# A change to a kernel

A Trainium2 kernel in raw Bass. Each change is traced through the code before it is run; then its result is given, and at the end why.

## The inputs

From the reference program:

~~~python
kernel_name = 'mk_early_fusion_d1_tok_img2048_r4_0b6e7c'
~~~

The reference program's inputs, by name, type and shape:

~~~text
x: float32 [8, 256, 64, 2]
txt: float32 [8, 128, 512]
L0_tok_log_dt: float32 [256]
L0_tok_B_ri: float32 [256, 64, 2]
L0_tok_inv_A_real: float32 [256, 64]
L0_tok_A_imag: float32 [256, 64]
L0_attn_Wq: float32 [512, 512]
L0_attn_Wk: float32 [128, 512]
L0_attn_Wv: float32 [128, 512]
L0_attn_Wo: float32 [512, 512]
L0_ffn_gate_w: float32 [64, 512]
L0_ffn_w_gate: float32 [64, 512, 352]
L0_ffn_w_up: float32 [64, 512, 352]
L0_ffn_w_down: float32 [64, 352, 512]
L0_ffn_sw_gate: float32 [512, 704]
L0_ffn_sw_up: float32 [512, 704]
L0_ffn_sw_down: float32 [704, 512]
~~~

## The kernel

This version passes the check below. Parts that the changes do not touch are left out, as marked.

~~~python
from contextlib import ExitStack
import numpy as np
import concourse.bass as bass
from concourse import mybir
F32 = mybir.dt.float32
F32R = mybir.dt.float32r
BF16 = mybir.dt.bfloat16
U32 = mybir.dt.uint32
ALU = mybir.AluOpType
ACT = mybir.ActivationFunctionType
AX = mybir.AxisListType
P = 128
WxT_SIZE = 6144
ARENA = 28544
LATE = 10752
EARLY = 2
SHARED_UNITS = 15
class Arena:
    def __init__(self, nc, name, tensor, base):
        self.nc, self.name, self.tensor, self.base, self.views = nc, name, tensor, base, 0
    def view(self, offset, dims, dtype):
        assert offset + int(np.prod(dims)) <= self.tensor.shape[1]
# ... lines 23 to 25 left out
def part(arena, offset, dims, dtype=F32):
    return arena.view(offset, dims, dtype)
class Shared:
    def __init__(self, arena, D, IS, SEQ):
# ... lines 30 to 39 left out
        assert n >= 17792
        self.d_raw = part(arena, n, [2, self.SC, D])
        self.d = part(arena, n, [2, self.SC, D], F32R)
        assert n + 2 * self.SC * D <= 25472
# ... lines 44 to 48 left out
        assert self.NT == 3 and 2 * self.SC + self.NT == SHARED_UNITS and n + 2 * SEQ <= 28160
    def into_hidden(self, T, out, c, g):
        last = 3 * self.KC - 1
        for n in range(last + 1):
            k, (xa, wa) = n // 3, ((0, 0), (0, 1), (1, 0))[n % 3]
            m = T.matmul(out, self.gu[:, wa, g, k, self.SO[c]:self.SO[c] + self.SW[c]], self.x2[:, xa, k, :],
                         start=(n == 0), stop=(n == last))
        return m
    def out_of_hidden(self, T, out, s):
        last = 3 * self.SC - 1
        for n in range(last + 1):
            c, (xa, wa) = n // 3, ((0, 0), (0, 1), (1, 0))[n % 3]
            m = T.matmul(out, self.h[0:self.SW[c], xa, c, s * P:(s + 1) * P], self.d[0:self.SW[c], wa, c, :],
                         start=(n == 0), stop=(n == last))
        return m
class Late:
    def __init__(self, arena, KC, D, E, SEQ, CAP, I):
        self.arena = arena
# ... lines 67 to 75 left out
        self.after = n
        self.ident = part(arena, n + 192, [P])
# ... lines 78 to 86 left out
    I = w_down.shape[1]
# ... lines 88 to 92 left out
def state_space_phase(nc, x, log_dt, B_ri, inv_A_real, A_imag, ident_in, h_dram, bulk, arena, late,
                      Wq, Wk, Wv, Wo, gate_w, WxT, WoT, gwT):
    CH, H, N, _ = x.shape
    NA, STEP = h_dram.shape[1], h_dram.shape[3]
    HALF = H // 2
    CHUNK = 16
    NCHUNK = HALF // CHUNK
    QCH = 2 * CHUNK
    CA = CH * NA
    with ExitStack() as ctx:
        def sb(name, shape, dt=F32):
            return ctx.enter_context(nc.sbuf_tensor(name, shape, dt))
        def ps(name, shape, dt=F32):
            return ctx.enter_context(nc.psum_tensor(name, shape, dt))
        def sem(name):
            return ctx.enter_context(nc.semaphore(name))
        C = sb("ss_C", [P, CH, 2, N, 2])
        Bn = sb("ss_B", [P, 2, N, 2])
        ar = sb("ss_ar", [P, 2, N])
        ai = sb("ss_ai", [P, 2, N])
        dt = sb("ss_dt", [P, 2])
        ident = sb("ss_ident", [P, P])[:]
# ... lines 115 to 123 left out
        Qm = part(arena, first, [2, HALF, STEP])
        e = part(arena, first + 2 * HALF * STEP, [4, CH, HALF])
        zp = part(arena, first + 2 * HALF * STEP + 4 * CH * HALF, [5, 2, HALF])
        zgT = part(arena, first + 2 * HALF * STEP + (4 * CH + 10) * HALF, [4, HALF])
        E = part(late.arena, 4096 + 2 * HALF * NA, [2, CH, HALF])
        wt = sb("ss_wt", [P, 2, HALF])
        Za = part(late.arena, 4096, [2, HALF, NA])
        squares = sb("ss_squares", [P, 2 * HALF * STEP // 8])
        squares16 = squares[:].rearrange("p (r h b) -> p r h b", r=2, h=HALF)
# ... lines 133 to 139 stand in the diff
        weights = [(wm, o) for wm in (Wq, Wk, Wv, Wo) for o in range(wm.shape[0] // P)]
        NW = len(weights)
        NX = NW - Wo.shape[0] // P
        rows = bulk[:, 0:NW * D].rearrange("p (n d) -> p n d", n=NW)
        grow = bulk[0:NE, NW * D:(NW + 1) * D]
        minus_zi = C[:].rearrange("p c s n r -> p (c s n r)")[:, 0:HALF * NA].rearrange("p (h a) -> p h a", h=HALF)
        factor = (Za[:, 0], Za[:, 1], minus_zi)
        minus_one = part(arena, ARENA - P, [P], F32R)
        def halves(n):
            if n < NX:
                return [WxT[:, r, :, n * P:(n + 1) * P] for r in range(2)]
            return [WoT[:, r, :, (n - NX) * P:(n - NX + 1) * P] for r in range(2)]
        psT = ps("ss_psT", [P, 5, 4, P])
# ... lines 153 to 159 stand in the diff
        e_read = sem("ss_e_read")
        p_ready = sem("ss_p_ready")
        q_ready = sem("ss_q_ready")
# ... lines 163 to 169 stand in the diff
        w_turned = sem("ss_w_turned")
        w_left = sem("ss_w_left")
        minus_ready = sem("ss_minus_ready")
# ... lines 173 to 209 stand in the diff
                nc.scalar.activation(halves(n)[1], turned_bank(2), ACT.Copy).then_inc(w_lo_done, 1)
            for n in range(NW):
                act.wait_ge(w_turned, n + 1)
                nc.scalar.activation(halves(n)[0], turned_bank(n % 2), ACT.Copy).then_inc(w_hi_done, 1)
                if n >= 1:
                    weights_low(n - 1)
            act.wait_ge(w_turned, NW + 1)
# ... lines 217 to 222 stand in the diff
            m.then_inc(q_squared, 1)
            act.wait_ge(q_half, 2)
            def last_squares(q):
                hs = slice(q * QCH, (q + 1) * QCH)
                for r in range(2):
                    m = nc.scalar.activation(squares32[:, q % 2, r], Qm[:, r, hs, STEP // 4:STEP // 2], ACT.Square)
                m.then_inc(q_squared, 1)
            last_squares(0)
# ... lines 231 to 242 stand in the diff
        @block.vector
        def _(dve):
            chain = [0]
            def link(ins):
                chain[0] += 1
                ins.then_inc(dve_step, 1)
                dve.wait_ge(dve_step, chain[0])
            V = nc.vector
# ... lines 251 to 256 stand in the diff
                link(V.tensor_scalar(xi[:, s], ai[:, s], dt[:, s:s + 1], 0.5, ALU.mult, ALU.mult))
            V.tensor_scalar(dr[:], xr[:], -1.0, 1.0, ALU.mult, ALU.add)
            V.tensor_tensor(t1[:], xr[:], xr[:], ALU.mult)
            link(V.tensor_tensor(t2[:], xi[:], xi[:], ALU.mult))
            link(V.tensor_tensor(inv[:], dr[:], dr[:], ALU.mult))
            link(V.tensor_tensor(inv[:], inv[:], t2[:], ALU.add))
            link(V.reciprocal(inv[:], inv[:]))
            link(V.tensor_tensor(t1[:], t1[:], t2[:], ALU.add))
            link(V.tensor_scalar(t1[:], t1[:], -1.0, 1.0, ALU.mult, ALU.add))
            V.tensor_tensor(zg[:, 0], t1[:], inv[:], ALU.mult)
# ... lines 267 to 272 stand in the diff
            link(V.tensor_tensor(xr[:], Bn[:, :, :, 1], dr[:], ALU.mult))
            V.tensor_tensor(t1[:], t1[:], t2[:], ALU.subtract)
            link(V.tensor_tensor(t3[:], t3[:], xr[:], ALU.add))
            V.tensor_tensor(zg[:, 2], t1[:], inv[:], ALU.mult)
            V.tensor_tensor(zg[:, 3], t3[:], inv[:], ALU.mult).then_inc(zg_ready, 1)
            dve.wait_ge(turned, 1)
            link(V.tensor_copy(zgT, psT[:, 0]))
            dve.wait_ge(turned, 2)
            Cr = psT[:, 1:3].rearrange("p u v h -> p (u v) h")
            Ci = psT[:, 3:5].rearrange("p u v h -> p (u v) h")
            g = [zgT[:, 2 + r:3 + r, :].to_broadcast([P, CH, HALF]) for r in range(2)]
# ... lines 284 to 296 left out
            for r in range(2):
                V.tensor_copy(Qm[:, r, :, 1], power[0][r])
            for i in range(5):
                squared(power[i + 1][0], power[i + 1][1], power[i][0], power[i][1])
            squared(Za[:, 0, :, 1], Za[:, 1, :, 1], power[5][0], power[5][1])
            n = 2
            while n < NA:
                squared(Za[:, 0, :, n], Za[:, 1, :, n], Za[:, 0, :, n // 2], Za[:, 1, :, n // 2])
                m = n - 1
                u = [Za[:, r, :, n:n + 1].to_broadcast([P, HALF, m]) for r in range(2)]
                v = [Za[:, r, :, 1:n] for r in range(2)]
                o = [Za[:, r, :, n + 1:2 * n] for r in range(2)]
                t = [bt[:, j * 1024:j * 1024 + HALF * m].rearrange("p (h a) -> p h a", a=m) for j in range(2)]
                V.tensor_tensor(o[0], u[0], v[0], ALU.mult)
                V.tensor_tensor(t[0], u[1], v[1], ALU.mult)
                V.tensor_tensor(o[1], u[0], v[1], ALU.mult)
                link(V.tensor_tensor(t[1], u[1], v[0], ALU.mult))
# ... lines 314 to 319 stand in the diff
                zb = [a[:, hs].rearrange("p (h a) -> p h a", a=1).to_broadcast([P, nh, count]) for a in z]
                a = [Qm[:, r, hs, old] for r in range(2)]
                o = [Qm[:, r, hs, new] for r in range(2)]
                V.tensor_tensor(o[0], a[0], zb[0], ALU.mult)
                V.tensor_tensor(t[0], a[1], zb[1], ALU.mult)
                V.tensor_tensor(o[1], a[0], zb[1], ALU.mult)
                link(V.tensor_tensor(t[1], a[1], zb[0], ALU.mult))
                return o, t
# ... lines 328 to 330 left out
            def even_powers(squared, hs, n):
                a = [Qm[:, r, hs, n // 2:n] for r in range(2)]
                o = [Qm[:, r, hs, n:2 * n:2] for r in range(2)]
                V.tensor_tensor(o[0], squared[:, 0], squared[:, 1], ALU.subtract)
                V.scalar_tensor_tensor(out=o[1], in0=a[0], scalar=2.0, in1=a[1], op0=ALU.mult, op1=ALU.mult)
            every = slice(0, HALF)
            for i in range(1, 4):
                n = 2 ** i
                m = link(sums(*products(every, slice(0, n), slice(n, 2 * n), power[i], n)))
            dve.sem_inc(q_half, 1)
            n = STEP // 4
            odd = products(every, slice(1, n, 2), slice(n + 1, 2 * n, 2), power[4], n // 2)
            sums(*odd)
            dve.wait_ge(q_squared, 1)
            even_powers(squares16, every, n)
            dve.drain()
            dve.sem_inc(q_half, 1)
            def basis(q):
                hs = slice(q * QCH, (q + 1) * QCH)
                n = STEP // 2
                wait(dve, q_ready, q)
                odd = products(hs, slice(1, n, 2), slice(n + 1, 2 * n, 2), power[5], n // 2)
# ... lines 353 to 376 stand in the diff
                                    ident)
            m.then_inc(e_read, 1)
            pe.wait_ge(zg_ready, 1)
            for j in range(4):
                m = T.transpose(psT[:, 0, j, :], zg[:, j].rearrange("p s n -> p (s n)"), ident)
            m.then_inc(turned, 2)
            pe.wait_ge(w_loaded, 16 * (NW + 1))
            pe.wait_ge(minus_ready, 1)
            def weights_left(n):
                pe.wait_ge(w_hi_done, n + 1)
                wait(pe, w_lo_done, n)
                for k in range(KC):
                    ks = slice(k * P, (k + 1) * P)
                    T.matmul(psK[:, 2, ks], rows[:, n, ks], ident, start=True, stop=False)
                    m = T.matmul(psK[:, 2, ks], minus_one, halves(n)[0][:, k, :], start=False, stop=True)
                m.then_inc(w_left, 1)
            for n in range(NW + 1):
                wait(pe, w_hi_done, n - 1)
                for k in range(KC):
                    ks = slice(k * P, (k + 1) * P)
                    if n < NW:
                        m = T.transpose(psK[:, n % 2, ks], rows[:, n, ks], ident)
                    else:
                        m = T.transpose(psK[:, n % 2, k * NE:(k + 1) * NE], grow[:, ks], ident[0:NE, 0:NE])
                m.then_inc(w_turned, 1)
                if n >= 1:
                    weights_left(n - 1)
            pe.wait_ge(w_hi_done, NW + 1)
            pe.wait_ge(w_lo_done, NW)
# ... lines 406 to 424 stand in the diff
    inv = (np.float32(1.0) / np.float32(10000.0) ** (np.arange(0, HD, 2, dtype=np.float32) / np.float32(HD))).astype(np.float32)
    f = np.arange(SEQ, dtype=np.float32)[:, None] * inv[None]
    emb = np.concatenate([f, f], axis=-1)
    sign = np.where(np.arange(HD) < HD // 2, -1.0, 1.0).astype(np.float32)
    tiles = lambda a: np.ascontiguousarray(a.reshape(NT, P, HD).transpose(1, 0, 2))
    t = np.arange(P)
    return {
        "cos": tiles(np.cos(emb).astype(np.float32)),
        "sin": tiles(np.sin(emb).astype(np.float32) * sign),
        "ident": np.eye(P, dtype=np.float32),
        "upper": np.stack([(t[:, None] < t[None]).astype(np.float32), np.ones((P, P), np.float32)], axis=1),
# ... lines 436 to 444 left out
def wait_apart(engine, semaphore, value, carrier):
# ... lines 446 to 448 left out
    engine.sem_inc(carrier, 1)
def attention_phase(nc, h_dram, txt, tabs, WxT, WoT, gwT, acc, xrow, x2T_dram, slot_table, consts, bulk,
                    arena, experts, shared, staged, added, late, rows_in, staged1):
    (cos_in, sin_in, ident_in, upper_in, tok_in, slot_in) = tabs
    B, NA, S0, STEP = h_dram.shape
    D = NA * STEP
# ... lines 455 to 457 left out
    NH, NKV, HD = 16, 4, 32
# ... lines 459 to 466 left out
    with ExitStack() as ctx:
        def sb(name, shape, dt=F32):
            return ctx.enter_context(nc.sbuf_tensor(name, shape, dt))
        def sem(name):
            return ctx.enter_context(nc.semaphore("at_" + name))
        ident = late.ident
        ones = sb("at_ones", [P, HD])
        upper = sb("at_upper", [P, 2, P], BF16)
        cos = sb("at_cos", [P, NT, HD])[:]
        sin = sb("at_sin", [P, NT, HD])[:]
# ... lines 477 to 490 left out
        oTs = part(late.arena, 4096, [2, KC, SEQ], F32R)
# ... lines 492 to 495 left out
        qb = part(late.arena, 7168, [REP, SEQ], BF16)
        kb = part(late.arena, 7936, [NKV, SEQ], BF16)
# ... lines 498 to 505 left out
        x2_rows = part(late.arena, 8704, [NT, D + E])
# ... lines 507 to 515 left out
        es = part(late.arena, late.after, [NT, E])
# ... lines 517 to 523 left out
        pos = es
        over = lg[:]
        start = nc.sbuf_base
        hv = sb("at_hv", [P, NT * TOPK, E])
        threes = nc.alloc_sbuf_tensor_at("at_threes", [P, NT, TOPK // 2, E], BF16, offset=start)[:]
        sf = sb("at_sf", [P, NT * TOPK])
        si = sb("at_si", [P, 2, NT * TOPK], U32)
        tokf = sb("at_tokf", [P, NT])
# ... lines 532 to 537 stand in the diff
        q_ready, kv_ready, rope_q, rope_k = sem("q_ready"), sem("kv_ready"), sem("rope_q"), sem("rope_k")
        rope_add, v_copied = sem("rope_add"), sem("v_copied")
        heads_turned, qhi_ready, qlo_ready, qb_ready = sem("heads_turned"), sem("qhi_ready"), sem("qlo_ready"), sem("qb_ready")
        stacked = [sem(f"stacked{i}") for i in range(2)]
        raw_scores, max_ready = sem("raw_scores"), sem("max_ready")
        mrow_ready = sem("mrow_ready")
        scores_ready, probs_ready = sem("scores_ready"), sem("probs_ready")
        sums_done, pv_done = sem("sums_done"), sem("pv_done")
# ... lines 546 to 563 left out
        SC, SW = shared.SC, shared.SW
# ... lines 565 to 582 left out
        RAW_FROM = NH // 2
# ... lines 584 to 609 left out
        SCATTERS = NT * TOPK
        SCATTERED_LAST = 10
        @block.sync
        def _(sp):
            def rows_in(dst, b, done):
                for s in range(S0 // P):
                    sp.dma_start(dst[:, s, :].rearrange("p (a d) -> p a d", a=NA),
                                 h_dram[b, :, s * P:(s + 1) * P, :].rearrange("a p d -> p a d")).then_inc(done, 16)
                sp.dma_start(dst[:, S0 // P:NT, :], txt[b].rearrange("(s p) d -> p s d", p=P)).then_inc(done, 16)
            def stack(half):
                for g in (2 * half, 2 * half + 1):
                    rows = slice(HD * g, HD * (g + 1))
                    heads = slice(REP * g, REP * (g + 1))
# ... lines 623 to 628 left out
            def stack_max(half):
                heads = slice(half * NH // 2, (half + 1) * NH // 2)
# ... lines 631 to 645 left out
                sp.wait_ge(x2T_ready, KC * (d + 1))
                sp.dma_start(x2T_dram[d], x2T[:]).then_inc(x2T_stored, 16)
            def store_rows(d):
                sp.wait_ge(score_rows, d + 1)
                sp.dma_start(xrow[d * SEQ:(d + 1) * SEQ, :].rearrange("(s p) d -> p s d", p=P), x2_of(d))\
                    .then_inc(x2_stored, 16)
            def store_sums(c):
                sp.wait_ge(h2_ready, NT * (c + 1))
# ... lines 654 to 660 stand in the diff
            sp.dma_start(xrow[B * SEQ:B * SEQ + CAP, :], x2_rows[0:CAP, 0, :]).then_inc(pads_in, 16)
            sp.dma_start(acc[B * SEQ:B * SEQ + CAP, :], x2_rows[0:CAP, 0, 0:D]).then_inc(pads_in, 16)
            for b in ITERATIONS:
                nxt, main, prev, prev2, prev3 = flags(b)
                a, c, d, e = b + 1, b - 1, b - 2, b - 3
                if main:
                    wait(sp, scores_ready, NH * b)
                    stack(1)
# ... lines 669 to 712 left out
            load_gate_up(sp, late.gu, w_gate, w_up, 1, staged1)
            load_down(sp, late.d, w_down, 1, staged1)
# ... lines 715 to 717 left out
                sp.wait_ge(done, 16 * SCATTERS * B // 2)
            with nc.allow_non_contiguous_dma(reason="one word for each slot"):
                sp.dma_start(late.gather, slot_table.rearrange("(q c) a -> c (q a)", c=P)).then_inc(table_in, 16)
                sp.dma_start(late.scatter, slot_table.rearrange("(e c) a -> c (e a)", c=CAP)).then_inc(table_in, 16)
            for i in range(2, EARLY + 1):
                shared_rows_in(i)
            for done in (h2_stored, x2_stored, x2T_stored):
                sp.wait_ge(done, 16 * B)
# ... lines 726 to 733 stand in the diff
                    k, (xa, wa) = n // 3, ((0, 0), (0, 1), (1, 0))[n % 3]
                    m = T.matmul(out, xs[:, xa, k, x_cols], ws[:, wa, k, w_cols], start=(n == 0),
                                 stop=(n == 3 * KC - 1))
                return m
            def scores(b, h):
                if h in (0, NH // 2):
                    pe.wait_ge(stacked[2 * h // NH], STACK * (b + 1))
                wait(pe, probs_ready, NH * b + h)
                for kt in range(NT):
                    m = T.matmul(ps[:, kt, 0:SEQ], QT[:, NH + h // REP, kt * P:(kt + 1) * P], QT[:, h, :],
                                 start=True, stop=True)
                m.then_inc(scores_ready, 1)
            def values(G, q):
# ... lines 747 to 757 left out
                for j in range(REP):
                    w = ones[:, :] if sums else vv[:, b % 3, kt, HD * g:HD * (g + 1)]
                    m = T.matmul(ps[HD * j:HD * (j + 1), 3 + sums, 0:SEQ], w, PT[:, (REP * G + j) % RING, kt, :],
# ... lines 761 to 765 left out
            def raw(a, u):
# ... lines 767 to 772 left out
                T.matmul(ps[:, raw_bank(a, u), 0:SEQ], qb[:, r, s * P:(s + 1) * P], kb[:, g, :],
                         start=True, stop=True).then_inc(raw_scores, 1)
            def turn_x(a, k):
# ... lines 776 to 780 left out
                for s in range(NT):
                    m = T.transpose(ps[:, 5 + k % 2, s * P:(s + 1) * P], xn[:, s, k * P:(k + 1) * P], ident)
                m.then_inc(x_turned, 1)
            def project_q(a, s):
# ... lines 785 to 787 left out
                product(ps[:, 5, 0:NH * HD], xT, slice(s * P, (s + 1) * P), WxT, slice(0, NH * HD)).then_inc(q_ready, 1)
            def project_kv(a, s):
                wait(pe, rope_k, NT * a + s)
                wait(pe, v_copied, NT * a + s)
                product(ps[:, 6, 0:2 * NKV * HD], xT, slice(s * P, (s + 1) * P), WxT,
                        slice(NH * HD, (NH + 2 * NKV) * HD)).then_inc(kv_ready, 1)
            def turn_heads(a, i):
# ... lines 795 to 804 left out
                for s in range(NT):
                    m = T.transpose(ps[:, 5 + i % 3, s * P:(s + 1) * P], r1[:, s, r, :], ident)
                m.then_inc(heads_turned, 1)
            def project_out(c, i, bank=7):
# ... lines 809 to 816 left out
                m = product(ps[:, bank, :], oTs, slice(s * P, (s + 1) * P), WoT, slice(0, D),
# ... lines 818 to 820 left out
            def turn_x2(c, k, banks=(7,)):
# ... lines 822 to 826 left out
                for s in range(NT):
                    m = T.transpose(ps[:, banks[k % n], s * P:(s + 1) * P], x2_of(c)[:, s, k * P:(k + 1) * P], ident)
                m.then_inc(x2_turned, 1)
            def logits(d, bank=7):
                pe.wait_ge(x2T_ready, KC * (d + 1))
                for s in range(NT):
                    for k in range(KC):
                        m = T.matmul(ps[:, bank, s * E:(s + 1) * E], x2T[:, k, s * P:(s + 1) * P], gwT[:, k, :],
                                     start=(k == 0), stop=(k == KC - 1))
# ... lines 836 to 841 stand in the diff
                        m = T.matmul(ps[:, 7, 256 + s * E:256 + (s + 1) * E], upper[:, 0 if q == s else 1, :],
                                     mask[:, q, :], start=(q == 0), stop=(q == min(s, NT - 1)))
                m.then_inc(pos_ready, 1)
            def shared_unit(u):
                i, j = divmod(u, SHARED_UNITS)
                if j < 2 * SC:
                    c, g = divmod(j, 2)
                    N = SC * i + c
# ... lines 850 to 860 left out
                    shared.into_hidden(T, ps[0:SW[c], gate_bank(i, c) + g, 0:SEQ], c, g)\
# ... lines 862 to 872 left out
                shared.out_of_hidden(T, ps[:, out_bank(s), :], s).then_inc(s_down_done, 1)
# ... lines 874 to 940 left out
            turn_x2(B - 1, 3, (0, 1))
            shared_unit(6)
            logits(B - 1, 0)
            for u in range(7, 10):
                shared_unit(u)
            places(B - 1)
            for u in range(10, SHARED_UNITS * EARLY):
                shared_unit(u)
# ... lines 949 to 957 stand in the diff
                             scale=rstd[:, s:s + 1]).then_inc(xn_ready, 1)
            def exponentials(b, n):
                N = NH * b + n
                if N >= RING:
                    act.wait_ge(pv_done, N // REP - 1)
                act.wait_ge(scores_ready, N + 1)
                A.activation(PT[:, N % RING, :, :], ps[:, 0:NT, 0:SEQ], ACT.Exp, scale=float(HD) ** -0.5)\
                    .then_inc(probs_ready, 1)
            def bf16_heads(a, i):
                r = (REP, 0, 1, 2, 3)[i]
                act.wait_ge(qhi_ready, NTILE * a + i + 1)
                if r < REP:
                    A.activation(qb[:, r, :], qhi[:, r, :].bitcast(F32), ACT.Copy).then_inc(qb_ready, 1)
                    return
                for g in range(NKV):
                    rows = slice(HD * g, HD * (g + 1))
                    m = A.activation(kb[rows, g, :], qhi[rows, REP, :].bitcast(F32), ACT.Copy)
                m.then_inc(qb_ready, 1)
            def x2_copied(d, k, bank=7):
                act.wait_ge(x2_turned, KC * d + k + 1)
                wait(act, x2T_stored, 16 * d)
                A.activation(x2T[:, k, :], ps[:, bank, 0:SEQ], ACT.Copy).then_inc(x2T_ready, 1)
            def logits_copied(d, bank=7):
# ... lines 981 to 983 left out
                A.activation(lg[:], ps[:, bank, 0:NT * E].rearrange("p (s e) -> p s e", s=NT), ACT.Copy)\
                    .then_inc(lg_copied, 1)
            def gate_exponentials(d):
                act.wait_ge(gmax_ready, d + 1)
                wait(act, score_rows, d)
                for s in range(NT):
                    A.activation(es[:, s, :], lg[:, s, :], ACT.Exp, bias=nm[:, s:s + 1],
                                 accum_out=ssum[:, s:s + 1]).then_inc(gexp_ready, 1)
            def normalised2(d):
# ... lines 993 to 998 left out
                for s in range(NT):
                    A.activation(x2_of(d)[:, s, 0:D], hr[:, s, :], ACT.Identity, bias=shift2[:, s:s + 1],
                                 scale=rstd2[:, s:s + 1]).then_inc(x2_ready, 1)
            def shared_rows_hi(i):
                act.wait_ge(x2_in, 16 * (i + 1))
                A.activation(shared.x2[:, 0], shared.x2_raw[:, 1], ACT.Copy).then_inc(x2hi_ready, 1)
            def silu_shared(i, c):
# ... lines 1006 to 1008 left out
                A.activation(shared.sil[0:SW[c], :], ps[0:SW[c], gate_bank(i, c), 0:SEQ], ACT.Silu)\
                    .then_inc(s_silu_done, 1)
            def hi_shared(i, c):
# ... lines 1012 to 1014 left out
                A.activation(shared.h[0:SW[c], 0, c, :], shared.sh[0:SW[c], c % 2, :], ACT.Copy).then_inc(s_hi_done, 1)
            def out_hi(G):
                act.wait_ge(o_ready, G + 1)
                wait(act, proj_done, NT * (G // NKV))
                A.activation(oTs[:, 0, G % NKV, :], oT[:, G % NKV, :], ACT.Copy).then_inc(ohi_ready, 1)
            def weights_hi(m):
                raw, hi, lo = piece(m)
                act.wait_ge(w_staged[min(m // KC, 2)], 16 * SC if m >= 2 * KC else 16)
# ... lines 1023 to 1028 stand in the diff
                for n in range(NH):
                    if main:
                        exponentials(b, n)
                    if nxt and n - 1 in KV_SLOT:
                        s = KV_SLOT[n - 1]
                        act.wait_ge(kv_ready, NT * a + s + 1)
                        act.wait_ge(rope_k, NT * a + s + 1)
                        if s == 0:
                            wait(act, pv_done, NKV * (a - 2))
                        A.activation(vv[:, a % 3, s, :], ps[:, 6, P:2 * P], ACT.Copy).then_inc(v_copied, 1)
                    if nxt and n in BF16_SLOT:
                        bf16_heads(a, BF16_SLOT[n])
                    if nxt and n == 0:
                        for k in range(KC):
                            act.wait_ge(x_turned, KC * a + k + 1)
                            A.activation(xT[:, 0, k, :], ps[:, 5 + k % 2, 0:SEQ], ACT.Copy).then_inc(xhi_ready, 1)
# ... lines 1045 to 1053 left out
                    if nxt and n == 7:
                        for i in range(NTILE):
# ... lines 1056 to 1058 left out
                            A.activation(qhi[:, (REP, 0, 1, 2, 3)[i], :], ps[:, 5 + i % 3, 0:SEQ], ACT.Copy)\
# ... lines 1060 to 1109 left out
            shared_rows_hi(EARLY)
        @block.vector
        def _(dve):
            V = nc.vector
            V.memset(mhalf[:], -0.5)
            V.memset(base[:], 0.0)
            V.memset(maxes, 0.0)
            V.memset(kb, 0.0)
# ... lines 1118 to 1124 stand in the diff
                steps[step] += 1
                ins.then_inc(step, 1)
                dve.wait_ge(step, steps[step])
            def statistics(a):
                dve.wait_ge(a_in, 16 * 3 * (a + 1))
                for s in range(NT):
                    ins = V.bn_stats(bn[:, s, :], xn[:, s, :])
                link(ins, stats_step)
# ... lines 1133 to 1143 left out
            def rope(a, s, bank, heads, ready, used):
# ... lines 1145 to 1150 left out
                tiles = slice(0, REP) if heads == NH else slice(REP, NTILE)
# ... lines 1152 to 1157 left out
                V.tensor_tensor(o1, x, table(cos, slice(0, HD)), ALU.mult)
                V.tensor_tensor(o2[:, :, :, 0:half], x[:, :, :, half:HD], table(sin, slice(0, half)), ALU.mult)
                V.tensor_tensor(o2[:, :, :, half:HD], x[:, :, :, 0:half], table(sin, slice(half, HD)), ALU.mult)\
# ... lines 1161 to 1210 left out
            def routing(d, n):
# ... lines 1212 to 1239 left out
                if n == 6:
# ... lines 1241 to 1246 left out
                    dve.sem_inc(pos_read, 1)
            def slots(e):
# ... lines 1249 to 1253 left out
                link(V.tensor_scalar(tokf[:], tokf[:], float(SEQ), None, ALU.add), route_step)
                dve.sem_inc(slots_ready, 1)
            def shared_rows_lo(i):
                dve.wait_ge(x2hi_ready, i + 1)
                V.tensor_tensor(shared.x2[:, 1], shared.x2_raw[:, 1], shared.x2[:, 0].bitcast(F32), ALU.subtract)\
                    .then_inc(x2lo_ready, 1)
            def weights_lo(m):
                raw, hi, lo = piece(m)
# ... lines 1262 to 1267 stand in the diff
                for n in range(NH):
                    of, units = raw_units(b, n)
                    for u in units[0:2]:
                        row_maximum(of, u)
                    if n % REP == 0:
                        divide(NKV * b + n // REP - 2)
                    if prev and n in RESIDUAL_SLOT:
                        residual(c, RESIDUAL_SLOT[n])
# ... lines 1276 to 1372 left out
        def _(pool):
# ... lines 1374 to 1390 left out
            def places(d):
# ... lines 1392 to 1396 left out
                for s in range(NT):
                    ks = slice(s * TOPK, (s + 1) * TOPK)
# ... lines 1399 to 1406 left out
            def scatter(e, first, last):
                pool.wait_ge(slots_ready, e + 1)
                for m in range(first, last):
# ... lines 1410 to 1412 left out
            def add_shared(i):
                pool.wait_ge(so_ready, NT * (i + 1))
                pool.wait_ge(h2_stored, 16 * (B - 1))
                for half in range(2):
                    cols = slice(half * D // 2, (half + 1) * D // 2)
# ... lines 1418 to 1421 left out
            for b in ITERATIONS:
                nxt, main, prev, prev2, prev3 = flags(b)
                a, c, d, e = b + 1, b - 1, b - 2, b - 3
                for n in range(NH):
# ... lines 1426 to 1436 left out
                    if prev3 and b < B - 1 and n >= RAW_FROM:
                        first = SCATTERS * (n - RAW_FROM) // (NH - RAW_FROM)
                        last = SCATTERS * (n - RAW_FROM + 1) // (NH - RAW_FROM)
                        for m in range(first, last):
# ... lines 1441 to 1461 left out
            for p in range(2):
                G.indirect_dma_start(late.rows[:, p, :], None, xrow,
                                     bass.IndirectOffsetOnAxis(ap=late.gather[:, p:p + 1], axis=0))\
                    .then_inc(rows_in[p], 16)
def shared_chunks(IS):
    SC = (IS + P - 1) // P
    SW = [IS // SC + (1 if c < IS % SC else 0) for c in range(SC)]
    return SC, SW, [sum(SW[:c]) for c in range(SC)]
def experts_phase(nc, acc, xrow, x2T_dram, slot_table, w_gate, w_up, w_down, bulk, shared, staged, added,
                  late, rows_in, staged1):
    E, D, I = w_gate.shape
    NSEQ, _, KC, SEQ = x2T_dram.shape
    CAP = slot_table.shape[0] // E
    T = NSEQ * SEQ
# ... lines 1476 to 1479 left out
    SC, SW = shared.SC, shared.SW
# ... lines 1481 to 1485 left out
    for u in range(UNITS):
        n = max(0, (u - AHEAD) * (PAIRS - 1) * GAPS // (UNITS - AHEAD))
        unit_body.append(n // GAPS if u >= AHEAD else -1)
        if u >= AHEAD:
            assert (n // GAPS, n % GAPS) not in gap_units
# ... lines 1491 to 1500 left out
    with ExitStack() as ctx:
        def sb(name, shape, dt=F32):
            return ctx.enter_context(nc.sbuf_tensor(name, shape, dt))
        def sem(name):
            return ctx.enter_context(nc.semaphore(name))
        ident, gather_all, scatter_all, xg = late.ident, late.gather, late.scatter, late.rows
        bulk_gu, bulk_d = pair_places(bulk, KC, I, IC, D)
        wgu = [bulk_gu, late.gu]
        wd = [bulk_d, late.d]
# ... lines 1510 to 1516 left out
        ps = ctx.enter_context(nc.psum_tensor("mo_ps", [P, 8, 512], F32))
# ... lines 1518 to 1561 left out
        def _(pe):
# ... lines 1563 to 1592 left out
            for p in range(PAIRS):
# ... lines 1594 to 1597 left out
                for k in range(KC):
                    m = M.transpose(ps[:, 0, k * P:(k + 1) * P], xg[:, p % 3, k:D:KC], ident)
# ... lines 1600 to 1613 left out
                for c in range(IC):
                    m = M.transpose(ps[0:IW[c], 3, c * P:(c + 1) * P], hm[:, c * P:c * P + IW[c]], ident)
# ... lines 1616 to 1626 left out
        def _(act):
            A = nc.scalar
            def split_x2(i):
                act.wait_ge(x2_in, 16 * (i - EARLY))
                A.activation(shared.x2[:, 0], shared.x2_raw[:, 1], ACT.Copy).then_inc(x2hi_ready, 1)
            def after_unit(u):
# ... lines 1633 to 1635 left out
                if step < 2 * SC and g == 0:
                    act.wait_ge(s_gate_done, n + 1)
                    wait(act, s_mult_done, n)
                    A.activation(shared.sil[0:SW[c], :], ps[0:SW[c], gate_bank(c), 0:SEQ], ACT.Silu)\
                        .then_inc(s_silu_done, 1)
                if step < 2 * SC and g == 1:
# ... lines 1642 to 1644 left out
                    A.activation(shared.h[0:SW[c], 0, c, :], shared.sh[0:SW[c], c % 2, :], ACT.Copy)\
# ... lines 1646 to 1650 left out
            for p in range(PAIRS):
# ... lines 1652 to 1655 left out
                A.activation(sil[:], ps[:, 1, 0:I], ACT.Silu).then_inc(silu_done, 1)
# ... lines 1657 to 1662 left out
                A.activation(y[:, p % 2, 0, :], ps[0:CAP, 4, :], ACT.Copy).then_inc(ya_ready, 1)
        @block.vector
        def _(dve):
# ... lines 1666 to 1695 left out
            def after_unit(u, multiplied=False):
# ... lines 1697 to 1699 left out
                if is_up(u):
                    if not multiplied:
# ... lines 1702 to 1712 left out
            for p in range(PAIRS):
# ... lines 1714 to 1731 left out
                after_unit(gap_units.get((p, 1)), multiplied=True)
# ... lines 1733 to 1738 left out
        def _(pool):
            G = nc.gpsimd
            def add_pair(p):
                for e in range(2):
                    for half in range(2):
                        cols = slice(half * D // 2, (half + 1) * D // 2)
# ... lines 1745 to 1748 left out
            def add_shared(i):
                wait(pool, so_ready, NT * (i - EARLY + 1))
                for half in range(2):
                    cols = slice(half * D // 2, (half + 1) * D // 2)
# ... lines 1753 to 1775 left out
def build(nc, a, out):
# ... lines 1777 to 1782 left out
    STEP = 64
    h = nc.dram_tensor("tokens_h", (B, D // STEP, S0, STEP), F32).ap()
# ... lines 1785 to 1788 left out
    with ExitStack() as outer:
        bulk = outer.enter_context(nc.sbuf_tensor("bulk", [P, 2 * 4 * (SEQ // P) * SEQ], F32))
        start = nc.sbuf_base
        assert start % 32 == 0
        arena = Arena(nc, "arena", outer.enter_context(nc.sbuf_tensor("arena", [P, ARENA], F32)), start)
        start = nc.sbuf_base
        assert start % 32 == 0
        late = Late(Arena(nc, "late", outer.enter_context(nc.sbuf_tensor("late", [P, LATE], F32)), start),
# ... lines 1797 to 1803 left out
        with ExitStack() as ctx:
            NX = sum(a["L0_attn_W" + w].shape[0] for w in "qkv")
            assert 2 * KC * NX == WxT_SIZE
            WxT = part(arena, 0, [2, KC, NX], F32R)
            WoT = part(late.arena, 0, [2, KC, D], F32R)
            gwT = ctx.enter_context(nc.sbuf_tensor("gwT", [P, KC, E], F32))
            state_space_phase(nc, a["x"], *[a["L0_tok_" + w] for w in ("log_dt", "B_ri", "inv_A_real", "A_imag")],
                              a["ident"], h, bulk, arena, late, *[a["L0_attn_W" + w] for w in "qkvo"], a["L0_ffn_gate_w"],
                              WxT, WoT, gwT)
            attention_phase(nc, h, a["txt"], [a[w] for w in ("cos", "sin", "ident", "upper", "tok", "slot")],
                            WxT, WoT, gwT, out, xrow, x2T, table, a["empty"], bulk,
                            arena, experts + shared, places, staged, added, late, rows_in, staged1)
        experts_phase(nc, out, xrow, x2T, table, *experts, bulk, places, staged, added, late, rows_in, staged1)
# ... lines 1817 to 1833 left out
~~~

## The check

Each version is built for the chip and then run in the instruction-level simulator with its race detector on. The run must end, and the outputs must be finite and agree with the reference within bounds. A version can fail by a data race, a semaphore race, a deadlock, NaN or inf, wrong values, a read of memory that it has not written, or a refusal by the build. The simulator fills memory that was never written with NaN and refuses most reads of bytes that still belong to an earlier tile.

## Change 1, to the kernel above

~~~diff
--- before.py
+++ after.py
@@ -133,7 +133,8 @@
         squares32 = squares[:].rearrange("p (j r h b) -> p j r h b", j=2, r=2, h=QCH)
         bt = e.rearrange("p t c h -> p (t c h)")
         Pm = bulk[:, 0:8 * CHUNK * CA].rearrange("p (j t h q) -> p j t h q", j=2, t=4, h=CHUNK)
-        out = part(late.arena, 4096 + 2 * HALF * (NA + CH), [2, CHUNK, STEP])
+        HPB = CHUNK // 2
+        out = part(late.arena, 4096 + 2 * HALF * (NA + CH), [2, 2, HPB, STEP])
         D = Wq.shape[1]
         KC = D // P
         NE = gate_w.shape[0]
@@ -153,7 +154,8 @@
         psK = ps("ss_psK", [P, 3, 512])
         def turned_bank(n):
             return psK[:, n, :].rearrange("p (k o) -> p k o", k=KC)
-        loaded = sem("ss_loaded")
+        rates_in, b_in, x_in = sem("ss_rates_in"), sem("ss_b_in"), sem("ss_x_in")
+        za_ready, minus_zi_ready = sem("ss_za_ready"), sem("ss_minus_zi_ready")
         exps = sem("ss_exps")
         zg_ready = sem("ss_zg_ready")
         turned = sem("ss_turned")
@@ -163,7 +165,7 @@
         q_half = sem("ss_q_half")
         q_squared = sem("ss_q_squared")
         multiplied = sem("ss_multiplied")
-        evacuated = sem("ss_evacuated")
+        evacuated = [sem(f"ss_evacuated{s}") for s in range(2)]
         stored = [sem(f"ss_stored{j}") for j in range(2)]
         dve_step = sem("ss_dve_step")
         w_loaded = sem("ss_w_loaded")
@@ -173,37 +175,40 @@
         w_hi_done = sem("ss_w_hi_done")
         w_lo_done = sem("ss_w_lo_done")
         block = ctx.enter_context(nc.Block())
-        HPB = 512 // STEP
-        NBANK = CHUNK // HPB
+        assert HPB * STEP == 512 and 2 * CA == P
+        def result_bank(k, s):
+            return psK[:, s, :] if k % 2 == 0 else psT[:, 1 + s].rearrange("p v h -> p (v h)")
         @block.sync
         def _(sp):
-            sp.dma_start(ar[:], inv_A_real.rearrange("(s p) n -> p s n", p=P)).then_inc(loaded, 16)
-            sp.dma_start(ai[:], A_imag.rearrange("(s p) n -> p s n", p=P)).then_inc(loaded, 16)
             with nc.allow_non_contiguous_dma(reason="256 values of log_dt"):
-                sp.dma_start(dt[:], log_dt.rearrange("(s p) -> p s", p=P)).then_inc(loaded, 16)
+                sp.dma_start(dt[:], log_dt.rearrange("(s p) -> p s", p=P)).then_inc(rates_in, 16)
+            sp.dma_start(ar[:], inv_A_real.rearrange("(s p) n -> p s n", p=P)).then_inc(rates_in, 16)
+            sp.dma_start(ai[:], A_imag.rearrange("(s p) n -> p s n", p=P)).then_inc(rates_in, 16)
             sp.dma_start(Bn[:].rearrange("p s n r -> p s (n r)"),
-                         B_ri.rearrange("(s p) n r -> p s (n r)", p=P)).then_inc(loaded, 16)
-            sp.dma_start(ident, ident_in).then_inc(loaded, 16)
+                         B_ri.rearrange("(s p) n r -> p s (n r)", p=P)).then_inc(b_in, 16)
+            sp.dma_start(ident, ident_in).then_inc(x_in, 16)
             for s in range(2):
                 sp.dma_start(C[:, :, s].rearrange("p c n r -> p c (n r)"),
-                             x[:, s * P:(s + 1) * P].rearrange("c p n r -> p c (n r)")).then_inc(loaded, 16)
+                             x[:, s * P:(s + 1) * P].rearrange("c p n r -> p c (n r)")).then_inc(x_in, 16)
             for n, (wm, o) in enumerate(weights):
                 sp.dma_start(rows[:, n], wm[o * P:(o + 1) * P, :]).then_inc(w_loaded, 16)
             sp.dma_start(grow, gate_w).then_inc(w_loaded, 16)
             for k in range(NCHUNK):
-                sp.wait_ge(evacuated, NBANK * (k + 1))
                 for s in range(2):
-                    h0 = s * HALF + k * CHUNK
-                    sp.dma_start(h_dram[:, :, h0:h0 + CHUNK, :].rearrange("c a h b -> (c a) (h b)"),
-                                 out[s * CA:(s + 1) * CA, k % 2].rearrange("p h b -> p (h b)"))\
-                        .then_inc(stored[k % 2], 16)
+                    sp.wait_ge(evacuated[s], k + 1)
+                    for g in range(2):
+                        h0 = s * HALF + k * CHUNK + g * HPB
+                        sp.dma_start(h_dram[:, :, h0:h0 + HPB, :].rearrange("c a h b -> (c a) (h b)"),
+                                     out[g * CA:(g + 1) * CA, k % 2, s].rearrange("p h b -> p (h b)"))\
+                            .then_inc(stored[k % 2], 16)
             for j in range(2):
-                sp.wait_ge(stored[j], 16 * 2 * NCHUNK // 2)
+                sp.wait_ge(stored[j], 16 * 4 * NCHUNK // 2)
         @block.scalar
         def _(act):
-            act.wait_ge(loaded, 16 * 7)
+            act.wait_ge(rates_in, 16 * 3)
+            nc.scalar.activation(dt[:], dt[:], ACT.Exp).then_inc(exps, 1)
             nc.scalar.activation(ar[:], ar[:], ACT.Exp).then_inc(exps, 1)
-            nc.scalar.activation(dt[:], dt[:], ACT.Exp).then_inc(exps, 1)
+            act.wait_ge(x_in, 16 * 3)
             nc.scalar.activation(minus_one, ident, ACT.Copy, scale=-1.0).then_inc(minus_ready, 1)
             def weights_low(n):
                 act.wait_ge(w_left, n + 1)
@@ -217,6 +222,9 @@
             nc.scalar.activation(gwT[:], psK[:, NW % 2, 0:KC * NE].rearrange("p (k e) -> p k e", k=KC), ACT.Copy)\
                 .then_inc(w_hi_done, 1)
             weights_low(NW - 1)
+            act.wait_ge(e_read, 1)
+            act.wait_ge(za_ready, 1)
+            nc.scalar.activation(minus_zi, Za[:, 1], ACT.Copy, scale=-1.0).then_inc(minus_zi_ready, 1)
             act.wait_ge(q_half, 1)
             for r in range(2):
                 m = nc.scalar.activation(squares16[:, r], Qm[:, r, :, STEP // 8:STEP // 4], ACT.Square)
@@ -231,12 +239,11 @@
             last_squares(1)
             for k in range(NCHUNK):
                 if k >= 2:
-                    act.wait_ge(stored[k % 2], 16 * 2 * (k // 2))
-                for j in range(NBANK):
-                    n = k * NBANK + j
-                    act.wait_ge(multiplied, n + 1)
-                    nc.scalar.activation(out[:, k % 2, j * HPB:(j + 1) * HPB, :].rearrange("p h b -> p (h b)"),
-                                         psK[:, n % 2, :], ACT.Copy).then_inc(evacuated, 1)
+                    act.wait_ge(stored[k % 2], 16 * 4 * (k // 2))
+                act.wait_ge(multiplied, k + 1)
+                for s in range(2 if k < NCHUNK - 1 else 1):
+                    nc.scalar.activation(out[:, k % 2, s].rearrange("p h b -> p (h b)"), result_bank(k, s), ACT.Copy)\
+                        .then_inc(evacuated[s], 1)
                 if k % 2 == 1 and k // 2 + 2 < HALF // QCH:
                     act.wait_ge(q_ready, k // 2 + 1)
                     last_squares(k // 2 + 2)
@@ -251,6 +258,7 @@
             for table in (Qm, Za):
                 V.memset(table[:, 0, :, 0:1], 1.0)
                 V.memset(table[:, 1, :, 0:1], 0.0)
+            dve.wait_ge(rates_in, 16 * 3)
             dve.wait_ge(exps, 2)
             for s in range(2):
                 V.tensor_scalar(xr[:, s], ar[:, s], dt[:, s:s + 1], -0.5, ALU.mult, ALU.mult)
@@ -267,6 +275,7 @@
             link(V.scalar_tensor_tensor(out=zg[:, 1], in0=xi[:], scalar=2.0, in1=inv[:], op0=ALU.mult, op1=ALU.mult))
             for s in range(2):
                 link(V.tensor_scalar(inv[:, s], inv[:, s], dt[:, s:s + 1], 2.0, ALU.mult, ALU.mult))
+            dve.wait_ge(b_in, 16)
             V.tensor_tensor(t1[:], Bn[:, :, :, 0], dr[:], ALU.mult)
             V.tensor_tensor(t2[:], Bn[:, :, :, 1], xi[:], ALU.mult)
             V.tensor_tensor(t3[:], Bn[:, :, :, 0], xi[:], ALU.mult)
@@ -314,6 +323,7 @@
                 V.tensor_tensor(o[0], o[0], t[0], ALU.subtract)
                 link(V.tensor_tensor(o[1], o[1], t[1], ALU.add))
                 n *= 2
+            dve.sem_inc(za_ready, 1)
             def products(hs, old, new, z, count):
                 nh = hs.stop - hs.start
                 t = [bt[:, j * 2048:j * 2048 + nh * count].rearrange("p (h a) -> p h a", a=count) for j in range(2)]
@@ -353,24 +363,29 @@
                 dve.wait_ge(q_squared, q + 2)
                 even_powers(squares32[:, q % 2], hs, n)
                 sums(*odd).then_inc(q_ready, 1)
-            link(V.tensor_scalar(minus_zi, Za[:, 1], -1.0, None, ALU.mult))
             dve.wait_ge(w_turned, NW + 1)
             for k in range(NCHUNK):
                 hs = slice(k * CHUNK, (k + 1) * CHUNK)
                 if k % 2 == 0:
                     basis(k // 2)
                 if k >= 2:
-                    dve.wait_ge(multiplied, NBANK * (k - 1))
+                    dve.wait_ge(multiplied, k - 1)
                 for t, (er, zr) in enumerate(((0, 0), (1, 1), (0, 2), (1, 0))):
                     eb = E[:, er, :, hs].rearrange("p c (h a) -> p h c a", a=1).to_broadcast([P, CHUNK, CH, NA])
+                    if k == 0 and zr == 2:
+                        dve.wait_ge(minus_zi_ready, 1)
                     zb = factor[zr][:, hs].rearrange("p h (c a) -> p h c a", c=1).to_broadcast([P, CHUNK, CH, NA])
                     o = Pm[:, k % 2, t].rearrange("p h (c a) -> p h c a", c=CH)
                     m = V.tensor_tensor(o, eb, zb, ALU.mult)
                 m.then_inc(p_ready, 1)
+            last = NCHUNK - 1
+            dve.wait_ge(stored[last % 2], 16 * 4 * (last // 2))
+            dve.wait_ge(multiplied, NCHUNK)
+            V.tensor_copy(out[:, last % 2, 1].rearrange("p h b -> p (h b)"), result_bank(last, 1)).then_inc(evacuated[1], 1)
         @block.tensor
         def _(pe):
             T = nc.tensor
-            pe.wait_ge(loaded, 16 * 7)
+            pe.wait_ge(x_in, 16 * 3)
             for r in range(2):
                 for c in range(CH):
                     m = T.transpose(psT[:, 1 + 2 * r + c // 4, c % 4, :], C[:, c, :, :, r].rearrange("p s n -> p (s n)"),
@@ -406,19 +421,19 @@
             for k in range(NCHUNK):
                 pe.wait_ge(q_ready, k // 2 + 1)
                 pe.wait_ge(p_ready, k + 1)
-                for j in range(NBANK):
-                    n = k * NBANK + j
-                    if n >= 2:
-                        pe.wait_ge(evacuated, n - 1)
-                    for i in range(HPB):
-                        h = j * HPB + i
-                        for t in range(4):
-                            for s in range(2):
-                                half = slice(64 * s, 64 * s + 64)
-                                basis = Qm[half, t // 2, k * CHUNK + h, :]
-                                m = T.matmul(psK[half, n % 2, i * STEP:(i + 1) * STEP],
-                                             Pm[half, k % 2, t, h, :], basis, start=(t == 0), stop=(t == 3))
-                    m.then_inc(multiplied, 1)
+                if k >= 2:
+                    for s in range(2):
+                        pe.wait_ge(evacuated[s], k - 1)
+                for i in range(HPB):
+                    for t in range(4):
+                        for s in range(2):
+                            half = slice(64 * s, 64 * s + 64)
+                            for g in range(2):
+                                h = g * HPB + i
+                                m = T.matmul(result_bank(k, s)[g * CA:(g + 1) * CA, i * STEP:(i + 1) * STEP],
+                                             Pm[half, k % 2, t, h, :], Qm[half, t // 2, k * CHUNK + h, :],
+                                             start=(t == 0), stop=(t == 3))
+                m.then_inc(multiplied, 1)
 def shape_constants(B, SEQ, E, CAP):
     HD = 32
     NT = SEQ // P
@@ -532,6 +547,7 @@
         toki = sb("at_toki", [P, 2, NT], U32)
         upf = PT[:, 0, 0, 0:2 * P].rearrange("p (a t) -> p a t", a=2)
         ps = ctx.enter_context(nc.psum_tensor("at_ps", [P, 8, 512], F32))
+        ident_ok = sem("ident_ok")
         consts_in, consts_ok, ones_ok, table_set = sem("consts_in"), sem("consts_ok"), sem("ones_ok"), sem("table_set")
         a_in, var_ready, rstd_ready, xn_ready = sem("a_in"), sem("var_ready"), sem("rstd_ready"), sem("xn_ready")
         x_turned, xhi_ready, xlo_ready = sem("x_turned"), sem("xhi_ready"), sem("xlo_ready")
@@ -654,7 +670,8 @@
                 sp.dma_start(acc[c * SEQ:(c + 1) * SEQ, :].rearrange("(s p) d -> p s d", p=P), hr[:])\
                     .then_inc(h2_stored, 16)
             rows_in(xn, 0, a_in)
-            for dst, src in ((ident, ident_in), (cos, cos_in), (sin, sin_in), (upf, upper_in),
+            sp.dma_start(ident, ident_in).then_inc(ident_ok, 16)
+            for dst, src in ((cos, cos_in), (sin, sin_in), (upf, upper_in),
                              (tokf[:], tok_in), (iota[:], slot_in[0]), (slot0[:], slot_in[1])):
                 sp.dma_start(dst, src).then_inc(consts_in, 16)
             sp.wait_ge(ones_ok, 1)
@@ -726,8 +743,7 @@
         @block.tensor
         def _(pe):
             T = nc.tensor
-            pe.wait_ge(consts_in, 16 * 7)
-            pe.wait_ge(consts_ok, 1)
+            pe.wait_ge(ident_ok, 16)
             pe.wait_ge(ones_ok, 1)
             def product(out, xs, x_cols, ws, w_cols, steps=range(3 * KC)):
                 for n in steps:
@@ -836,6 +852,8 @@
                 m.then_inc(logits_ready, 1)
             def places(d):
                 pe.wait_ge(mask_ready, d + 1)
+                if d == 0:
+                    pe.wait_ge(consts_ok, 1)
                 wait(pe, pos_read, d)
                 for s in range(NT + 1):
                     for q in range(min(s, NT - 1) + 1):
@@ -949,9 +967,7 @@
         @block.scalar
         def _(act):
             A = nc.scalar
-            act.wait_ge(consts_in, 16 * 7)
             act.wait_ge(ones_ok, 1)
-            A.activation(upper[:], upf, ACT.Copy).then_inc(consts_ok, 1)
             def normalised(a, s):
                 act.wait_ge(rstd_ready, a + 1)
                 A.activation(xn[:, s, :], xn[:, s, :], ACT.Identity, bias=shift[:, s:s + 1],
@@ -1023,6 +1039,8 @@
                 A.activation(hi, raw, ACT.Copy).then_inc(w_hi, 1)
             for s in range(NT):
                 normalised(0, s)
+            act.wait_ge(consts_in, 16 * 6)
+            A.activation(upper[:], upf, ACT.Copy).then_inc(consts_ok, 1)
             for b in ITERATIONS:
                 nxt, main, prev, prev2, prev3 = flags(b)
                 a, c, d, e = b + 1, b - 1, b - 2, b - 3
@@ -1118,7 +1136,6 @@
             V.memset(x2_rows[0:CAP, 0, :], 0.0)
             V.memset(ones[:], 1.0)
             V.memset(QT[SPLIT:QR, NH:NH + NKV, :].bitcast(F32), 1.0).then_inc(ones_ok, 1)
-            dve.wait_ge(consts_in, 16 * 7)
             dve.wait_ge(ones_ok, 1)
             steps = {stats_step: 0, row_step: 0, route_step: 0, divide_step: 0}
             def link(ins, step):
@@ -1262,6 +1279,7 @@
                 dve.wait_ge(w_hi, m + 1)
                 V.tensor_tensor(lo, raw, hi.bitcast(F32), ALU.subtract).then_inc(w_lo, 1)
             statistics(0)
+            dve.wait_ge(consts_in, 16 * 6)
             for b in ITERATIONS:
                 nxt, main, prev, prev2, prev3 = flags(b)
                 a, c, d, e = b + 1, b - 1, b - 2, b - 3
~~~

### Trace

1. The diff, in order.
 - `out` becomes `[2, 2, HPB, STEP]` (buffer, s, h, b); `HPB` = 8.
 - `loaded` splits into `rates_in`, `b_in`, `x_in`; `za_ready` and `minus_zi_ready` are new; `evacuated` becomes two semaphores, one per s.
 - `result_bank(k, s)`: psK banks 0/1 for even k, psT banks 1/2 for odd k.
 - SP: load order, four stores per chunk, final count `16 * 4 * NCHUNK // 2`.
 - ACT: the two Exp swapped, an added wait on `x_in`, `minus_zi` moved here, evacuation per s, with s = 1 of the last chunk skipped.
 - DVE: split waits, `sem_inc(za_ready)`, `multiplied` counted per chunk, last copy into `out[:, last % 2, 1]` with an increment of `evacuated[1]`.
 - PE: `x_in` wait, new matmul nest, one `multiplied` per chunk.
 - Attention: `ident_ok` split off `consts_in` (now 6 loads), the copy into `upper` placed later, `consts_ok` waited for in `places(0)`, DVE wait after `statistics(0)`.

2. Sizes. STEP = 64 and D = NA * STEP; the PSUM width `ps[:, bank, :]` of 512 holds D, so NA = 8, and `2 * CA == P` gives CA = 64, CH = 8. `squares` and `Pm` fit HALF = 128, so NCHUNK = 8, QCH = 32. `out` held 2*16*64 = 2048 words and holds 2*2*8*64 = 2048 now. No growth.

3. Loads. Exp on `dt` and `ar` waits for 48 on `rates_in`, exactly three DMAs. DVE reads `ai` after the same 48, and `Bn` first at `V.tensor_tensor(t1[:], Bn[:, :, :, 0]...` after `b_in` 16. PE reads C and `ident` after `x_in` 48 (ident plus two halves of C). ACT reads `ident` for `minus_one` after the same. Each wait is for the full total, so no partial DMA count can meet it.

4. `minus_zi` overlays C. Can ACT write it while C is still read? The only printed readers of C are the PE transposes, the last of which carries `e_read`; ACT waits for 1. Za is complete at `dve.sem_inc(za_ready, 1)`, which follows a `link` that waits for the last add. DVE reads `minus_zi` only at zr == 2, after `dve.wait_ge(minus_zi_ready, 1)`. Could this deadlock? ACT reaches it after `weights_low(NW - 1)`, which needs PE only; PE needs ACT's weight copies only. DVE raises `za_ready` before any wait on `q_squared`. No cycle.

5. Matmul nest, k = 0, i = 0, t = 0: (s=0,g=0) writes psK bank 0, partitions 0..63; (0,1) bank 0, partitions 64..127; (1,0) and (1,1) the same in bank 1. The contraction rows are `half`, so row tile s always goes to bank s. The Trainium skill's PSUM page says writes from different row tiles into one bank x quadrant collide; here they never share a bank. For accumulation, `start` at t = 0 clears bits in bank s x quadrants g. The columns of i-1 in that region finished with t = 3 before i begins, so no open group is cleared. Sums are right.

6. Mapping. Bank s, partition g*64 + (c a), column i*64 + b holds h = s*128 + 16k + 8g + i. The store takes `out[g*CA:(g+1)*CA, k % 2, s]` to `h0 = s * HALF + k * CHUNK + g * HPB`. These agree.

7. Bank reuse. k = 0 writes psK banks 0/1 after PE's waits `w_hi_done, NW + 1` and `w_lo_done, NW`, so ACT's weight reads are over. k = 1 writes psT banks 1/2, whose old contents DVE used for E; `p_ready` 2 comes behind products of E. k = 2 waits for 1 on each `evacuated[s]`; k = 7 waits for 6, chunks 0..5, including chunk 5 in the same banks. Pm: DVE at k waits for `multiplied` k-1, chunks 0..k-2. All good. PE matmuls complete in program order by the TensorE page, so one increment on the last is enough.

8. `out` reuse. ACT at k = 2 waits for `stored[0]` 64: four DMAs of chunk 0. k = 7 waits for `stored[1]` 192: chunks 1, 3, 5. DVE waits for the same 192 before its last copy. Chunk 7's stores start only after ACT itself passed 192, so they cannot fill that count early. The end count is 256 = 16 stores per j times 16.

9. `evacuated[1]` now has two incrementing engines: ACT for k = 0..6 (seven times) and DVE once for k = 7. SP waits for k + 1 in turn. Can DVE's increment come before ACT's seventh? DVE passes these waits first: `stored[1]` >= 192, which covers chunk 5 and so `evacuated` >= 6, and `multiplied` >= 8. PE raises 8 after `pe.wait_ge(evacuated[s], k - 1)` with k = 7, which is 6, and after `q_ready` 4 and `p_ready` 8, both DVE's own. Behind `q_ready` stands `q_squared` 5, from ACT's `last_squares(3)`, issued at k = 3. None of these carries ACT's evacuation of chunk 6.

10. The values at the failure. ACT has done chunk 5, so `evacuated[1]` = 6. ACT at k = 6 still has `stored[0]` >= 192, `multiplied` >= 7 and two activations ahead. PE runs chunk 7 meanwhile, since psT banks are free; `multiplied` reaches 8. DVE copies psT bank 2 to `out[:, 1, 1]` and raises `evacuated[1]` to 7. SP, at k = 6, s = 1, waits for 7: that is met without ACT's copy to `out[:, 0, 1]`. The preceding `evacuated[0]` >= 7 only covers ACT's s = 0 copy, which is issued before the s = 1 copy. So a wait can be met by either of two unordered increments, and the store of chunk 6 may read unwritten new data.

11. Would usual timing hide it? Chunk 7 has 8*4*2*2 = 128 matmuls, at least 25 ns each, over 3 us, against two 512-wide activations. The order by time would normally be right, so values would come out correct. The detector judges order by waits, however, and no wait supplies it.

12. DVE and ACT reading at the end: banks psT 2 and psT 1, different, and PE is finished. No collision.

13. Attention. `ident` has its own 16, waited for by PE. `upper` is written by ACT after `consts_in` 96 (six DMAs) and read by PE in `places` after `consts_ok`. `upf` overlays PT slot 0, written later by ACT's own exponentials, which wait for `scores_ready`. DVE's `cos`/`sin` reads follow its moved wait; `statistics(0)` uses `xn` behind `a_in`. Pool's opening lines are left out, so its waits cannot be judged.

14. Weighing: the arithmetic, banks and buffers close. What remains is `evacuated[1]`, raised by ACT and DVE with nothing ordering ACT's chunk 6 increment against DVE's. The forecast is a semaphore race at SP's wait for 7; the dependent data race on `out[:, 0, 1]` is its consequence.

Verdict before the run: it fails with a semaphore race (chance of passing: 12 in 100).

### Result

The version failed with a semaphore race.

~~~text
SemaphoreRace: DVE (I-488) increments semaphore 122:ss_evacuated1 from 7 to 8 and is not ordered after SP (I-136)'s wait for it >= 7, which can be met by Activation (I-237) (incremented it to 7) and also by this update: on hardware the wait may pass after either.
~~~

## Trying a fix

Steps 9 and 10 found it: SP's wait for 7 on `ss_evacuated1` counts ACT's I-237, while DVE's I-488, numerically 7 to 8 here, is not ordered after it. DVE must first wait for ACT's seven increments; that keeps the split evacuation and needs no new semaphore.

~~~diff
--- before.py
+++ after.py
@@ -382,4 +382,5 @@
             dve.wait_ge(stored[last % 2], 16 * 4 * (last // 2))
             dve.wait_ge(multiplied, NCHUNK)
+            dve.wait_ge(evacuated[1], last)
             V.tensor_copy(out[:, last % 2, 1].rearrange("p h b -> p (h b)"), result_bank(last, 1)).then_inc(evacuated[1], 1)
         @block.tensor
~~~

`last` is 7, ACT's own total on `evacuated[1]`. DVE's increment then follows every increment that SP's wait counted, so the race closes, and so does the early store of chunk 6. ACT reaches its seventh increment without the DVE copy, so no cycle arises. Chunk 7's first stores raise `stored[1]` only behind the 192 that ACT awaited. The remaining risk is a second fault in the attention part, where lines are left out. Chance of passing: 86 in 100.

The patched version passed the check.

The passing run confirms that `dve.wait_ge(evacuated[1], last)` closes the race, as the forecast said; it was not run on a chip. The patch gives up one overlap, because DVE's last copy can no longer run before ACT's s = 1 copy of chunk 6. A semaphore that only DVE raises, with SP's last s = 1 wait moved to it, would keep that overlap.

## Why change 1 failed

The rule that decides the case comes from the settled behaviour of a wait for at least a count: where every increment is 1, as here, an increment that the wait did not count must be ordered after the wait, or after the increments that the wait counted. Before change 1 only ACT raised `evacuated`, so its queue order protected the line.

A chip could be harmed: if DVE is first, SP may store `out[:, 0, 1]` while it still holds chunk 4. That order was not run, and how often a chip would meet it was not measured.

The trace in hindsight. The forecast was right, with the true cause. Step 9 decided it by tracing the waits ahead of DVE's increment and finding none that covers ACT's seventh; step 10 placed it at SP's wait for 7. One clause of step 4 is false: PE does not need "ACT's weight copies only". It also waits for `zg_ready` from DVE, for `w_loaded` from SP's loads and for `minus_ready` from ACT. Each of these is raised without a wait on `minus_zi_ready`, so they close no cycle and the step's conclusion holds.

The count in the message agrees with step 11 as far as the simulated order goes; its chip timing was not run. Since the patched version passed, the checker also found no fault in the doubts closed in steps 4 to 8, 12 and 13, nor in Pool's opening lines, which step 13 left open. The data race of step 14 was not reported; the patched version lacks its cause.

To carry over. When a change moves one increment of a counted semaphore to another engine, check for each wait for a lower count that the moved increment is ordered after that wait or after the increments which the wait counted; otherwise add that order or give the increment its own semaphore.
